# A change to a kernel

A Trainium2 kernel in raw Bass. Each change is traced through the code before it is run; then its result is given, and at the end why.

## The inputs

From the reference program:

~~~python
kernel_name = 'mk_conv_attn_hybrid_d4_conv_nchw1024_r4_e5d30c'
~~~

The reference program's inputs, by name, type and shape:

~~~text
x: float32 [8, 256, 16, 16]
L0_conv_theta_w: float32 [128, 256]
L0_conv_theta_b: float32 [128]
L0_conv_phi_w: float32 [128, 256]
L0_conv_phi_b: float32 [128]
L0_conv_g_w: float32 [128, 256]
L0_conv_g_b: float32 [128]
L0_conv_wz_w: float32 [256, 128]
L0_conv_wz_b: float32 [256]
L0_conv_bn_gamma: float32 [256]
L0_conv_bn_beta: float32 [256]
L1_conv_w1: float32 [64, 256, 1, 1]
L1_conv_peg_w: float32 [64, 1, 3, 3]
L1_conv_peg_b: float32 [64]
L1_conv_w2: float32 [64, 64, 3, 3]
L1_conv_w3: float32 [256, 64, 1, 1]
L1_conv_bn1_g: float32 [64]
L1_conv_bn1_b: float32 [64]
L1_conv_bn1_m: float32 [64]
L1_conv_bn1_v: float32 [64]
L1_conv_bn2_g: float32 [64]
L1_conv_bn2_b: float32 [64]
L1_conv_bn2_m: float32 [64]
L1_conv_bn2_v: float32 [64]
L1_conv_bn3_g: float32 [256]
L1_conv_bn3_b: float32 [256]
L1_conv_bn3_m: float32 [256]
L1_conv_bn3_v: float32 [256]
L2_attn_w_in: float32 [256, 768]
L2_attn_b_in: float32 [768]
L2_attn_w_out: float32 [256, 256]
L2_attn_b_out: float32 [256]
L2_ffn_weight: float32 [256, 256]
L3_attn_w_q: float32 [256, 256]
L3_attn_w_k: float32 [256, 256]
L3_attn_w_v: float32 [256, 256]
L3_attn_w_o: float32 [256, 256]
L3_ffn_We: float32 [8, 256, 256]
L3_ffn_be: float32 [8, 256]
L3_ffn_Wr: float32 [8, 256]
L3_ffn_br: float32 [8]
L3_ffn_Wo: float32 [256, 256]
L3_ffn_bo: float32 [256]
~~~

## The kernel

This version passes the check below. Parts that the changes do not touch are left out, as marked.

~~~python
from contextlib import ExitStack
import concourse.bass as bass
from concourse import mybir
F32 = mybir.dt.float32
BF16 = mybir.dt.bfloat16
I32 = mybir.dt.int32
ALU = mybir.AluOpType
ACT = mybir.ActivationFunctionType
AX = mybir.AxisListType
P = 128
BATCH, CH, IMG = 8, 256, 16
PIX = IMG * IMG
TOK = BATCH * PIX
NC2 = CH // P
INTER = 128
POOLED = PIX // 4
QUART = TOK // 4
WID = 64
PAD = IMG + 2
HEADS, DH = 16, 16
GROUPS = 4
EXPERTS = 8
SLOT = 32
QMAX = 2.0 ** 15 - 1.0
MIN_ABS = 1e-12
ROUND_1 = 1.5 * 2.0 ** 23
ROUND_256 = 1.5 * 2.0 ** 31
SQRT2 = 1.4142135
EPS = 1e-5
MASKED = -1e30
QUARTERS = (2, 0, 3, 1)
def columns(*fields):
    at, out = 0, {}
    for name, width in fields:
        out[name] = (at, width)
        at += width
    return out, at
FIX, FIX_N = columns(("ident", P), ("ones", P), ("stack", P), ("tie", 2 * EXPERTS),
                     ("low_half", 1), ("half_sign", 1), ("half_shift", 1), ("minus_half", 2))
FIXB, FIXB_N = columns(("ident", P), ("tri0", 4 * P), ("tri1", 2 * P))
# ... lines 41 to 45 left out
QUANT = W1["peg_b"][0]
WT, WT_N = columns(("in0", NC2 * 3 * CH), ("out0", NC2 * CH), ("in1", NC2 * 3 * CH), ("out1", NC2 * CH),
                   ("tern", NC2 * CH), ("bv0", CH), ("bo0", CH), ("bq0", NC2), ("bk0", NC2))
WM, WM_N = columns(("We", NC2 * EXPERTS * CH), ("Wr", NC2 * EXPERTS), ("Wo", NC2 * CH), ("be", CH), ("bo", NC2),
                   ("br", 2 * EXPERTS))
UNITS = 3 * GROUPS
RING = 6
OUT_LEAD = 0
BODY = 12
PT_RING = 9
STACKS = 3
LAG = 6
PARTS_OF_MAX = 2
Q_PARTS = (0, 0, 1, 1, 0, 2)
K_PARTS = (0, 1, 0, 1, 2, 0)
STACK = DH * len(Q_PARTS)
MAX_ROWS = PARTS_OF_MAX * HEADS // GROUPS
MAX_AT, BIAS_AT = STACK, STACK + MAX_ROWS
BIAS_ROWS = 6
def attention():
    out = [("S", u, u) for u in range(UNITS)]
    out += [("MS", g, 3 * g + 2) for g in range(GROUPS)]
    out += [("M", g, 3 * g + 4) for g in range(GROUPS)]
    out += [("X", u, u + LAG) for u in range(UNITS)]
    for g in range(GROUPS):
        last = 3 * (g | 1) + LAG
        out += [("O0", g, last + 4), ("O1", g, last + 4), ("OX", g, last + 6)]
    return out
LONG = ("V", "PR", "FF", "E")
FLOW = {
# ... lines 76 to 87 left out
AHEAD = {1: 6, 2: 12}
NORM_AHEAD = {1: {"LNa": 9, "LNb": 10}, 2: {"LNa": 15, "LNb": 16}}
BODIES = [(0, b) for b in range(BATCH)] + [(2, b) for b in range(BATCH)]
def body(stage, batch):
    return BODIES.index((stage - stage % 2, batch))
# ... lines 93 to 107 left out
JOBS = ("S", "M", "X", "OX", "T", "Q", "K", "V", "AT", "PR", "FF", "R", "GT", "GB", "E", "CT")
SETTLED = {"LNa": 2, "MS": 1, "OX": 1, "R": 1, "RT": 3, "E": 1}
def settled(piece):
    return SETTLED.get(piece[0], 0) + (piece[0] == "RT" and piece[3] == 3)
# ... lines 112 to 127 left out
class Counts:
    def __init__(self):
        self.bank, self.after, self.total = {}, {}, {}
        jobs = 0
        for p in in_order("tensor"):
            if p[0] in JOBS:
                self.bank[p] = jobs % RING
                jobs += 1
            self.add(p, [(name, k) for name, k in signals(p, self.bank.get(p)) if name.startswith("bank")])
        for p in in_order("others"):
            self.add(p, [(name, k) for name, k in signals(p, self.bank.get(p)) if not name.startswith("bank")])
    def add(self, piece, signalled):
        for name, k in signalled:
            self.total[name] = self.total.get(name, 0) + k
            self.after[piece, name] = self.total[name]
COUNTS = Counts()
def build(nc, x_in, fix_in, fixb_in, bias_in, w0_in, w1_in, wt_in, wm_in, parts_dram, out):
    ctx = ExitStack()
    with ctx:
        def sb(name, shape, dt=F32, c=ctx):
            return c.enter_context(nc.sbuf_tensor(name, shape, dt))
        def sem(name):
            return ctx.enter_context(nc.semaphore(name))
        ps = ctx.enter_context(nc.psum_tensor("ps", [P, 8, 512], F32))
# ... lines 152 to 155 left out
        X = sb("X", [P, 2 * BATCH, CH])
        def F(name, lo=0, n=None):
            at, w = FIX[name]
            return fix[:, at + lo:at + lo + (w - lo if n is None else n)]
        def FB(name, lo=0, n=None):
            at, w = FIXB[name]
            return fixb[:, at + lo:at + lo + (w - lo if n is None else n)]
        def T(name, lo=0, n=None):
            at, w = WT[name]
            return wt[:, at + lo:at + lo + (w - lo if n is None else n)]
        def M(name, lo=0, n=None):
            at, w = WM[name]
            return wm[:, at + lo:at + lo + (w - lo if n is None else n)]
# ... lines 169 to 179 left out
        folded = sem("folded")
        with ExitStack() as c1:
            def eb(name, shape, dt=F32):
                return sb(name, shape, dt, c1)
            w0 = eb("w0", [P, W0_N])
# ... lines 185 to 215 left out
            r1 = z
            r256 = xc
            n1 = z[:, 0, :]
            n256 = z[:, 1, :]
            h = xc[:, 0, :]
            pre = xc
            x2 = z
            turned_we = (xp[:, 0, :], xp[:, 1, :], ph[:, :])
            turned_be = pool_w[:, 0, 0:NC2 * EXPERTS]
            TURN_BANK = (2, 3, 4, 0, 6, 1, 6, 7)
            FOLD_BANK = (5, 2, 0, 4, 5, 3, 6, 4)
            FOLD_ORDER = (0, 1, 2, 3, 4, 6, 7, 5)
            BE_TURN_BANK, BE_FOLD_BANK = 5, 2
            def expert(e):
                return M("We").rearrange("p (c n) -> p c n", c=NC2)[:, :, e * CH:(e + 1) * CH]
            def A0(name, lo_=0, n=None):
                a_, w_ = W0[name]
                return w0[:, a_ + lo_:a_ + lo_ + (w_ - lo_ if n is None else n)]
            def A1(name, lo_=0, n=None):
                a_, w_ = W1[name]
                return w1[:, a_ + lo_:a_ + lo_ + (w_ - lo_ if n is None else n)]
            cols = iter(range(112))
            def col(n=1):
                c = [next(cols) for _ in range(n)]
                return small[:, c[0]:c[0] + n]
# ... lines 241 to 243 left out
            inv_rs = [col(1), col(1), col(2)]
            inv_g = [col(1), col(1), col(2)]
            mi = [col(1), col(1), col(2)]
            bnb = [col(1), col(1), col(2)]
            pb1 = col(1)
            aff_a = [col(1), col(1), col(2)]
            maxes = [col(8)] + [col(4) for _ in range(3)]
            gmax = [col(1) for _ in range(4)]
            tern_scale, tern_inv = col(1), col(1)
            top = [col(1) for _ in range(4)]
            scl = [col(1) for _ in range(4)]
            isc = [col(1) for _ in range(4)]
            fac = [isc[0], col(1), isc[2], isc[3]]
            facn = col(1), col(1), col(1), col(1)
            fold_turned = sem("fold_turned")
            fold_turned_out = sem("fold_turned_out")
# ... lines 260 to 291 left out
            scale_ready = sem("scale_ready")
            rounded = sem("rounded")
            parts_ready = sem("parts_ready")
            conv_done = sem("conv_done")
            relu_out = sem("relu_out")
            res_added = sem("res_added")
            x2_ready = sem("x2_ready")
            tok_done = sem("tok_done")
            tok_out_dve = sem("tok_out_dve")
            tok_out_act = sem("tok_out_act")
            block = c1.enter_context(nc.Block())
            @block.sync
            def _(sp):
                sp.dma_start(w0[:], w0_in).then_inc(w0_loaded, 16)
                for q in range(4):
                    for c in range(NC2):
                        sp.dma_start(
                            xc[:, c, q * QUART:(q + 1) * QUART].rearrange("p (b n) -> p b n", b=2),
                            x_in[2 * q:2 * q + 2, c * P:(c + 1) * P, :].rearrange("b p n -> p b n"),
                        ).then_inc(x_loaded[q], 16)
                sp.dma_start(fix[:], fix_in).then_inc(fix_loaded, 16)
                sp.dma_start(w1[:], w1_in).then_inc(w1_loaded, 16)
                sp.dma_start(fixb[:], fixb_in.bitcast(BF16)).then_inc(fixb_loaded, 16)
                sp.dma_start(wm[:], wm_in).then_inc(wm_loaded, 16)
                sp.dma_start(wt[:], wt_in).then_inc(wt_loaded, 16)
            @block.gpsimd
            def _(pool):
                pool.memset(hp1[:], 0.0).then_inc(padded_zero, 1)
                pool.memset(hp2[:], 0.0).then_inc(padded_zero, 1)
                pool.wait_ge(fix_loaded, 16)
                pool.wait_ge(bn_ve, 3)
                for k in range(3):
                    pool.tensor_tensor(inv_rs[k], inv_ve[k], F("minus_half", 0, 2 if k == 2 else 1),
                                       ALU.pow).then_inc(bn_pow, 1)
                def z_deviation(o):
                    pool.wait_ge(z_var, o + 1)
                    pool.tensor_tensor(z_rstd[:, o:o + 1], z_ve[:, o:o + 1], F("minus_half", 0, 1), ALU.pow)\
                        .then_inc(z_pow, 1)
                def add_x(o, n):
                    q = QUARTERS[n]
                    pool.wait_ge(z_scaled, 4 * o + n + 1)
                    x_ = x1[:, o, q * QUART:(q + 1) * QUART]
                    pool.tensor_tensor(x_, x_, xc[:, o, q * QUART:(q + 1) * QUART], ALU.add).then_inc(x1_by_pool, 1)
                z_deviation(0)
                add_x(0, 0)
                z_deviation(1)
                add_x(0, 2)
                add_x(1, 0)
                add_x(1, 2)
            @block.tensor
            def _(pe):
                def turn_expert(e):
                    for hh in range(NC2):
                        for c in range(NC2):
                            mm = pe.transpose(ps[:, TURN_BANK[e], hh * CH + c * P:hh * CH + (c + 1) * P],
                                              expert(e)[:, c, hh * P:(hh + 1) * P], F("ident"))
                    mm.then_inc(fold_turned, 1)
                def fold_expert(e):
                    pe.wait_ge(fold_turned_out, e + 1)
                    for c in range(NC2):
                        for hh in range(NC2):
                            mm = pe.matmul(ps[:, FOLD_BANK[e], c * CH:(c + 1) * CH],
                                           turned_we[e % 3][:, hh * CH + c * P:hh * CH + (c + 1) * P],
                                           M("Wo", hh * CH, CH), start=(hh == 0), stop=(hh == 1))
                    mm.then_inc(fold_done, 1)
# ... lines 357 to 388 left out
                for p in range(4):
# ... lines 390 to 392 left out
                    if p % 2:
                        mm.then_inc(turned, 1)
                pe.wait_ge(fold_turned_out, 3)
                pe.wait_ge(folded, 2)
                for hb in range(2):
                    pe.wait_ge(turned_out_act if hb else turned_out_dve, 1)
# ... lines 399 to 409 left out
                for o in range(NC2):
                    for q in range(4):
                        if o == 0 and q == 2:
                            pe.wait_ge(folded, 3)
                        if o == 0 and q == 3:
                            pe.wait_ge(tern_scaled, 1)
                        pe.matmul(ps[:, (6 + 4 * o + q) % 8, :], A0("wz", o * P, P), ys[:, q * QUART:(q + 1) * QUART],
                                  start=True, stop=True).then_inc(z_done, 1)
                def all_max(k, ready):
                    pe.wait_ge(max_ready, ready)
                    pe.matmul(ps[:, 7, 0:P], gmax[k].broadcast_to([P, P]), F("ident"), start=True, stop=True)\
                      .then_inc(max_rows, 1)
# ... lines 422 to 427 left out
                fold_expert(4)
                pe.wait_ge(fold_turned_out, 5)
                turn_expert(6)
                pe.wait_ge(wq_ready, 1)
                for q in range(4):
                    pe.wait_ge(parts_ready, q + 1)
                    if q == 0:
                        pe.wait_ge(fold_turned_out, 6)
                    k = 0
                    for part in (hi, lo):
                        for c in range(NC2):
                            o = c * TOK + q * QUART
                            mm = pe.matmul(ps[:, q, :], w1q[:, c, :], part[:, o:o + QUART], start=(k == 0), stop=(k == 3))
                            k += 1
                    mm.then_inc(conv_done, 1)
                all_max(1, 2)
                pe.wait_ge(folded, 4)
                fold_expert(6)
                pe.wait_ge(scale_ready, 2)
                turn_expert(7)
                for k, (src, wgt) in enumerate(((hp1, dwq), (hp2, w2q))):
                    for q in range(4):
                        pe.wait_ge(parts_ready, 4 + 4 * k + q + 1)
                        if k == 0:
                            pe.wait_ge(folded, min(4 + q, 6))
                            pe.wait_ge(fold_turned_out, 8 if q == 3 else 7)
                        for tap in range(9):
                            dy, dx = divmod(tap, 3)
                            mm = pe.matmul(ps[:, 4 * (1 - k) + q, :], wgt[:, tap, :],
                                           src[:, 2 * q:2 * q + 2, dy:dy + IMG, dx:dx + IMG],
                                           start=(tap == 0), stop=(tap == 8))
                        mm.then_inc(conv_done, 1)
                    all_max(2 + k, 3 + k)
                    if k == 0:
                        fold_expert(7)
                        for c in range(NC2):
# ... lines 464 to 466 left out
                    else:
                        fold_expert(5)
                        pe.wait_ge(fold_turned_out, 9)
                        for c in range(NC2):
                            mm = pe.matmul(ps[0:EXPERTS, BE_FOLD_BANK, 0:CH], turned_be[:, c * EXPERTS:(c + 1) * EXPERTS],
                                           M("Wo", c * CH, CH), start=(c == 0), stop=(c == 1))
                        mm.then_inc(fold_done, 1)
                for q in range(4):
                    pe.wait_ge(parts_ready, 12 + q + 1)
                    for o in range(NC2):
                        n = 2 * q + o
                        if n == 0:
                            pe.wait_ge(folded, 7)
                        if n == 6:
                            pe.wait_ge(folded, 9)
                        pe.matmul(ps[:, (4 + n) % 8, :], w3q[:, o * P:(o + 1) * P], hq3[:, q * QUART:(q + 1) * QUART],
                                  start=True, stop=True).then_inc(conv_done, 1)
                for n in range(8):
                    pe.wait_ge(x2_ready, 2 * (n // 2) + 2)
                    for k in range(2):
                        t = 2 * n + k
                        for c in range(NC2):
                            mm = pe.transpose(ps[:, (4 + n) % 8, k * CH + c * P:k * CH + (c + 1) * P],
                                              x2[:, c, t * P:(t + 1) * P], F("ident"))
                    mm.then_inc(tok_done, 1)
            @block.scalar
            def _(act):
                def expert_turned(e):
                    act.wait_ge(fold_turned, e + 1)
                    act.activation(turned_we[e % 3], ps[:, TURN_BANK[e], :], ACT.Copy).then_inc(fold_turned_out, 1)
                def expert_folded(e):
                    act.wait_ge(fold_done, FOLD_ORDER.index(e) + 1)
                    act.activation(expert(e), ps[:, FOLD_BANK[e], :].rearrange("p (c n) -> p c n", c=NC2),
                                   ACT.Copy).then_inc(folded, 1)
                act.wait_ge(w0_loaded, 16)
                for q in range(4):
                    act.wait_ge(theta_done, q + 1)
                    act.activation(th[:, q * QUART:(q + 1) * QUART], ps[:, q, :], ACT.Identity,
                                   bias=A0("theta_b")).then_inc(theta_out, 1)
                act.wait_ge(phi_done, 1)
                act.activation(ph[:, :], ps[:, 4, :], ACT.Identity, bias=A0("phi_b")).then_inc(phi_out, 1)
                act.wait_ge(w1_loaded, 16)
                act.activation(qsign[:], w1[:, 0:QUANT], ACT.Sign).then_inc(signs, 1)
# ... lines 510 to 517 left out
                act.wait_ge(turned, 2)
                act.activation(at[:, 2:4, :].rearrange("p a n -> p (a n)"), ps[:, 1, :], ACT.Copy).then_inc(turned_out_act, 1)
                yb = ys[:, :].rearrange("p (h k r n) -> p h r k n", h=2, k=2, r=2)
                for hb in range(2):
                    act.wait_ge(y_done, hb + 1)
                    for par in range(2):
                        act.activation(yb[:, hb, par], ps[:, 2 + 2 * par + hb, :].rearrange("p (k n) -> p k n", k=2),
                                       ACT.Copy).then_inc(y_out, 1)
                def scale_z(o, n):
                    sl = slice(QUARTERS[n] * QUART, (QUARTERS[n] + 1) * QUART)
                    act.wait_ge(z_affine, o + 1)
                    act.activation(x1[:, o, sl], ps[:, (6 + 4 * o + QUARTERS[n]) % 8, :], ACT.Identity, scale=z_a[:, o:o + 1],
                                   bias=z_b[:, o:o + 1]).then_inc(z_scaled, 1)
                expert_folded(2)
                for o in range(NC2):
# ... lines 533 to 537 left out
                for q in range(4):
                    sl = slice(q * QUART, (q + 1) * QUART)
                    act.activation(r256[:, :, sl], x1[:, :, sl], ACT.Copy, bias=ROUND_256, scale=isc[0]).then_inc(rounded, 1)
                    act.activation(r1[:, :, sl], x1[:, :, sl], ACT.Copy, bias=ROUND_1, scale=isc[0]).then_inc(rounded, 1)
                expert_folded(3)
                expert_folded(4)
                expert_turned(6)
                for k in range(1, 4):
                    act.wait_ge(scale_ready, k + 1)
                    for q in range(4):
                        sl = slice(q * QUART, (q + 1) * QUART)
                        src = ps[:, q, :] if k == 1 else h[:, sl]
                        act.activation(n256[:, sl], src, ACT.Copy, bias=ROUND_256, scale=fac[k]).then_inc(rounded, 1)
                        if q == 0:
                            act.wait_ge(facn_ready, k)
                        act.activation(n1[:, sl], src, ACT.Copy, bias=ROUND_1, scale=facn[k]).then_inc(rounded, 1)
                    if k == 1:
                        expert_folded(6)
                        expert_turned(7)
                    if k == 2:
                        expert_folded(7)
                        act.wait_ge(fold_turned, 9)
                        act.activation(turned_be, ps[:, BE_TURN_BANK, 0:NC2 * EXPERTS], ACT.Copy).then_inc(fold_turned_out, 1)
                    if k == 3:
                        expert_folded(5)
                        act.wait_ge(fold_done, 9)
                        act.activation(M("be")[0:EXPERTS, :], ps[0:EXPERTS, BE_FOLD_BANK, 0:CH], ACT.Copy).then_inc(folded, 1)
                    if k < 3:
                        for q in range(4):
                            sl = slice(q * QUART, (q + 1) * QUART)
                            act.wait_ge(conv_done, 4 * k + q + 1)
                            act.activation(h[:, sl], ps[:, 4 * (2 - k) + q, :], ACT.Relu, bias=bnb[k - 1],
                                           scale=aff_a[k - 1]).then_inc(relu_out, 1)
                for q in range(4):
                    sl = slice(q * QUART, (q + 1) * QUART)
                    for o in range(NC2):
                        act.wait_ge(res_added, 2 * q + o + 1)
                        act.activation(x2[:, o, sl], pre[:, o, sl], ACT.Relu, bias=bnb[2][:, o:o + 1]).then_inc(x2_ready, 1)
                for n in range(0, 8, 2):
                    act.wait_ge(tok_done, n + 1)
                    act.activation(X[:, 2 * n:2 * n + 2, :].rearrange("p a n -> p (a n)"), ps[:, (4 + n) % 8, :],
                                   ACT.Copy).then_inc(tok_out_act, 1)
            @block.vector
            def _(dve):
                steps = [0]
                def settle(ins):
                    steps[0] += 1
                    ins.then_inc(dve_done, 1)
                    dve.wait_ge(dve_done, steps[0])
# ... lines 587 to 606 left out
                dve.tensor_tensor(gt[:], ps[:, 5, :].rearrange("p (a n) -> p a n", a=4),
                                  A0("g_b").unsqueeze(1).broadcast_to([P, 4, INTER]), ALU.add).then_inc(g_out, 1)
                dve.wait_ge(signs, 1)
                dve.wait_ge(fix_loaded, 16)
                def quantised(name, dst):
                    a_, n_ = W1[name]
                    m_, s_ = qbits[:, a_:a_ + n_], qsign[:, a_:a_ + n_]
                    return dve.tensor_tensor(dst, m_, s_, ALU.mult)
# ... lines 615 to 633 left out
                for k, v_ in enumerate(("v1", "v2", "v3")):
                    dve.tensor_scalar(inv_ve[k], A1(v_), EPS, None, ALU.add).then_inc(bn_ve, 1)
                dve.wait_ge(bn_pow, 3)
                for k in range(3):
# ... lines 638 to 655 left out
                def stats_of(o, quarters):
                    for q in quarters:
                        dve.wait_ge(z_done, 4 * o + q + 1)
                        op = dve.bn_stats(zst[:, o, q, :], ps[:, (6 + 4 * o + q) % 8, :])
                    return op
                def variance(o):
                    settle(dve.bn_aggr(zmv[:, o, :], zst[:, o].rearrange("p a n -> p (a n)")))
                    dve.tensor_scalar(z_ve[:, o:o + 1], zmv[:, o, 1:2], EPS, None, ALU.add).then_inc(z_var, 1)
                def affine_z(o):
                    c = slice(o, o + 1)
                    bias = A0("wz_b", o, 1)
                    settle(dve.tensor_tensor(z_t[:, c], zmv[:, o, 0:1], bias, ALU.add))
                    settle(dve.tensor_tensor(z_t[:, c], bias, z_t[:, c], ALU.subtract))
                    dve.wait_ge(z_pow, o + 1)
                    settle(dve.tensor_tensor(z_a[:, c], z_rstd[:, c], A0("gamma", o, 1), ALU.mult))
                    dve.scalar_tensor_tensor(z_b[:, c], z_t[:, c], z_a[:, c], A0("beta", o, 1), ALU.mult, ALU.add)\
                       .then_inc(z_affine, 1)
                def add_x(o, n):
                    q = QUARTERS[n]
                    dve.wait_ge(z_scaled, 4 * o + n + 1)
                    x_ = x1[:, o, q * QUART:(q + 1) * QUART]
                    settle(dve.tensor_tensor(x_, x_, xc[:, o, q * QUART:(q + 1) * QUART], ALU.add))
                def max_x(o, n):
                    q = QUARTERS[n]
                    if n % 2 == 0:
                        dve.wait_ge(x1_by_pool, 2 * o + n // 2 + 1)
                    return dve.tensor_reduce(maxes[0][:, 4 * o + n:4 * o + n + 1], x1[:, o, q * QUART:(q + 1) * QUART],
                                             AX.X, ALU.max, apply_absolute_value=True)
# ... lines 684 to 700 left out
                def scale_of(k, n, acc_scale=None):
                    dve.wait_ge(max_rows, k + 1)
                    settle(dve.tensor_reduce(top[k], ps[:, 7, 0:P], AX.X, ALU.max))
                    if acc_scale is not None:
                        settle(dve.tensor_tensor(scl[k], top[k], acc_scale, ALU.mult))
                        settle(dve.tensor_scalar(scl[k], scl[k], MIN_ABS, 1.0 / QMAX, ALU.max, ALU.mult))
                    else:
                        settle(dve.tensor_scalar(scl[k], top[k], MIN_ABS, 1.0 / QMAX, ALU.max, ALU.mult))
                    if acc_scale is not None:
                        settle(dve.reciprocal(isc[k], scl[k]))
                        dve.tensor_tensor(fac[k], isc[k], acc_scale, ALU.mult).then_inc(scale_ready, 1)
                    else:
                        dve.reciprocal(isc[k], scl[k]).then_inc(scale_ready, 1)
                    if k:
                        dve.wait_ge(scale_ready, k + 1)
                        dve.tensor_tensor(facn[k], fac[k], F("low_half"), ALU.mult).then_inc(facn_ready, 1)
                def affine_of(k):
                    if k == 3:
                        settle(dve.tensor_scalar(aff_a[2], inv_g[2], scl[k], None, ALU.mult))
                    else:
                        settle(dve.tensor_tensor(aff_a[k - 1], inv_g[k - 1], scl[k], ALU.mult))
                settle(last_max)
                dve.tensor_reduce(gmax[0], maxes[0], AX.X, ALU.max).then_inc(max_ready, 1)
                scale_of(0, 1)
                hi3 = hi.rearrange("p (c n) -> p c n", c=NC2)
                lo3 = lo.rearrange("p (c n) -> p c n", c=NC2)
                for q in range(4):
                    sl = slice(q * QUART, (q + 1) * QUART)
                    dve.wait_ge(rounded, 2 * q + 1)
                    settle(dve.tensor_scalar(hi3[:, :, sl], r256[:, :, sl], ROUND_256, None, ALU.subtract))
                    dve.wait_ge(rounded, 2 * q + 2)
                    dve.scalar_tensor_tensor(lo3[:, :, sl], r1[:, :, sl], ROUND_1, hi3[:, :, sl],
                                             ALU.subtract, ALU.subtract).then_inc(parts_ready, 1)
                dve.wait_ge(padded_zero, 2)
                for k in range(1, 4):
                    for q in range(4):
                        sl = slice(q * QUART, (q + 1) * QUART)
                        if k == 1:
                            dve.wait_ge(conv_done, q + 1)
                            op = dve.tensor_reduce(maxes[k][:, q:q + 1], ps[:, q, :], AX.X, ALU.max,
                                                   apply_absolute_value=True)
                        else:
                            dve.wait_ge(relu_out, 4 * (k - 2) + q + 1)
                            op = dve.tensor_reduce(maxes[k][:, q:q + 1], h[:, sl], AX.X, ALU.max,
                                                   apply_absolute_value=True)
                        if k == 2 and q == 0:
                            settle(dve.tensor_scalar(T("tern"), T("tern"), tern_inv, ROUND_1, ALU.mult, ALU.add))
                            settle(dve.tensor_scalar(T("tern"), T("tern"), ROUND_1, -1.0, ALU.subtract, ALU.max))
                            settle(dve.tensor_scalar(T("tern"), T("tern"), 1.0, tern_scale, ALU.min, ALU.mult))
                    settle(op)
                    dve.tensor_reduce(gmax[k], maxes[k], AX.X, ALU.max).then_inc(max_ready, 1)
                    scale_of(k, 1, scl[0] if k == 1 else None)
                    affine_of(k)
                    for q in range(4):
                        sl = slice(q * QUART, (q + 1) * QUART)
                        dve.wait_ge(rounded, 8 * k + 2 * q + 1)
                        settle(dve.tensor_scalar(n256[:, sl], n256[:, sl], F("half_sign"), F("half_shift"),
                                                 ALU.mult, ALU.add))
                        dve.wait_ge(rounded, 8 * k + 2 * q + 2)
                        if k == 3:
                            dve.tensor_tensor(hq3[:, sl], n1[:, sl], n256[:, sl], ALU.add).then_inc(parts_ready, 1)
                        else:
                            dst = (hp1 if k == 1 else hp2)[:, 2 * q:2 * q + 2, 1:1 + IMG, 1:1 + IMG]
                            shape = "p (b h w) -> p b h w"
                            dve.tensor_tensor(dst, n1[:, sl].rearrange(shape, b=2, h=IMG),
                                              n256[:, sl].rearrange(shape, b=2, h=IMG), ALU.add).then_inc(parts_ready, 1)
                for q in range(4):
                    sl = slice(q * QUART, (q + 1) * QUART)
                    for o in range(NC2):
                        n = 2 * q + o
                        dve.wait_ge(conv_done, 12 + n + 1)
                        dve.scalar_tensor_tensor(pre[:, o, sl], ps[:, (4 + n) % 8, :], aff_a[2][:, o:o + 1], x1[:, o, sl],
                                                 ALU.mult, ALU.add).then_inc(res_added, 1)
                for n in range(1, 8, 2):
                    dve.wait_ge(tok_done, n + 1)
                    dve.tensor_copy(X[:, 2 * n:2 * n + 2, :].rearrange("p a n -> p (a n)"), ps[:, (4 + n) % 8, :])\
                       .then_inc(tok_out_dve, 1)
        with ExitStack() as c2:
            def lb(name, shape, dt=F32):
                return sb(name, shape, dt, c2)
            xn = lb("xn", [P, 2, 2, CH])
            xnT = lb("xnT", [P, 2, NC2, PIX])
            xnT3 = lb("xnT3", [P, 2, NC2, PIX])
# ... lines 784 to 793 left out
            QS = lb("QS", [P, STACKS, HEADS, PIX], BF16)
            KS = lb("KS", [P, STACKS, HEADS, PIX], BF16)
            V = lb("V", [P, STACKS, 2, HEADS, SLOT])
            nmax = lb("nmax", [P, 2, GROUPS, 2, 4])
            nparts = lb("nparts", [P, 2, 2, P], BF16)
            PT = lb("PT", [P, PT_RING, 512])
            OT = lb("OT", [P, 2, PIX])
# ... lines 801 to 815 left out
            def wait(eng, name, piece, less=0):
                value = COUNTS.after.get((piece, name)) if piece else None
                if value is not None and value - less > asked.get((id(eng), name), 0):
                    asked[id(eng), name] = value - less
                    eng.wait_ge(sems[name], value - less)
            def bank_number(piece):
                if piece is None:
                    return None
                return 6 + piece[3] % 2 if piece[0] == "O1" else COUNTS.bank.get(piece)
            def full(eng, piece):
                wait(eng, f"bank_full{bank_number(piece)}", piece)
            def drained(eng, piece, less=0):
                wait(eng, f"bank_drained{bank_number(piece)}", piece, less)
            def bank(piece):
                return ps[:, COUNTS.bank[piece], :]
            def drain(piece):
                return sems[f"bank_drained{COUNTS.bank[piece]}"]
            def flat(ap):
                return ap.rearrange("p a n -> p (a n)")
            def which(stage):
                return stage % 2
            def normT(stage, batch):
                return xnT3[:, batch % 2] if stage == 3 else xnT[:, which(stage)]
            def before(piece, by=1):
                return piece[0], piece[1], piece[2] - by, piece[3]
            def previous(kind, stage, batch, n, by=1):
                at = body(stage, batch) - by
                if at < 0:
                    return None
                s, b = BODIES[at]
                return kind, s + stage % 2, b, n
            def stack(stage, batch):
                return body(stage, batch) % STACKS
            def earlier_unit(kind, stage, batch, n, by, per):
                return previous(kind, stage, batch, (n - by) % per, (by - n + per - 1) // per)
            def pt_slot(piece, unit):
                return (UNITS * body(*piece[1:3]) + unit) % PT_RING
            def rows_of(stage):
                return slice(0, BIAS_AT + (BIAS_ROWS if stage == 0 else 0))
            def sync_piece(sp, piece):
# ... lines 856 to 880 left out
                if kind == "CT":
                    wait(sp, "out_stored", before(piece))
                    drained(sp, piece)
                    sp.dma_start(out[OUT_LEAD + batch:OUT_LEAD + batch + 1, :, :].rearrange("b (c p) n -> p (b c) n", p=P),
# ... lines 885 to 912 left out
            def tensor_piece(pe, piece):
# ... lines 914 to 918 left out
                mm = None
                def turn4(src):
                    for c in range(NC2):
                        for t in range(2):
                            mm = pe.transpose(d[:, c * PIX + t * P:c * PIX + (t + 1) * P],
                                              src[:, t, c * P:(c + 1) * P], F("ident"))
                    return mm
                def rows(w, src):
                    for o in range(NC2):
                        for c in range(NC2):
                            mm = pe.matmul(d[:, o * PIX:(o + 1) * PIX], w[:, c, o], src[:, c, :],
                                           start=(c == 0), stop=(c == 1))
                    return mm
                def toks(w, wstep, w_at, src, width=CH):
                    for t in range(2):
                        for c in range(NC2):
                            mm = pe.matmul(d[:, t * width:(t + 1) * width], src[:, c, t * P:(t + 1) * P],
                                           w[:, c * wstep + w_at:c * wstep + w_at + width],
                                           start=(c == 0), stop=(c == 1))
                    return mm
# ... lines 939 to 1026 left out
                if kind in ("FF", "R"):
                    drained(pe, ("T", stage, batch, 0))
                    if piece == ("R", 3, 0, 0):
                        pe.wait_ge(folded, 9)
                    if kind == "FF":
                        mm = toks(T("tern"), CH, 0, normT(stage, batch))
# ... lines 1033 to 1054 left out
            def turn_by_dim(act, m):
                by_head = T(("in0", "in1")[m]).rearrange("p (c k o h d) -> p c k o h d", c=NC2, k=3, o=NC2, h=P // DH)
                for k, scale in enumerate((DH ** -0.5, 1.0)):
                    for o in range(NC2):
                        act.activation(by_dim[:, m, k, :, o].rearrange("p c (d h) -> p c d h", d=DH),
                                       by_head[:, :, k, o].rearrange("p c h d -> p c d h"),
                                       ACT.Copy, scale=scale).then_inc(turned_by_dim, 1)
            def scalar_piece(act, piece):
                kind, stage, batch, n = piece
                par = batch % 2
                def copy_out(dst):
                    act.activation(dst, bank(piece), ACT.Copy).then_inc(drain(piece), 1)
# ... lines 1067 to 1121 left out
            def pt_free(eng, piece):
                earlier = earlier_unit("X", *piece[1:], PT_RING, UNITS)
                if earlier:
                    full(eng, ("O1", *earlier[1:3], earlier[3] // 3))
# ... lines 1126 to 1129 left out
                def settle(ins):
                    local[0] += 1
                    ins.then_inc(sems["dve_step"], 1)
                    wait(dve, "dve_step", piece, settled(piece) - local[0])
                def rows_of_x():
                    return xt[:, par] if stage == 3 else X[:, 2 * batch:2 * batch + 2, :]
# ... lines 1136 to 1174 left out
                    dve.tensor_tensor(chosen[rows, :], FB("ident", MAX_AT, half)[rows, :],
                                      FB("ident", MAX_AT + half, half)[rows, :], ALU.add).then_inc(sems["own_rows"], 1)
# ... lines 1177 to 1228 left out
                def wide(v):
                    return v.unsqueeze(2).broadcast_to([P, 2, EXPERTS])
                def first_largest(D, one):
                    settle(dve.scalar_tensor_tensor(C, D, 0.0, F("tie").rearrange("p (t e) -> p t e", t=2),
                                                    ALU.is_equal, ALU.mult))
                    settle(dve.tensor_reduce(m, C, AX.X, ALU.max))
                    settle(dve.tensor_tensor(one, C, wide(m), ALU.is_equal))
# ... lines 1236 to 1279 left out
                def _(sp):
                    for k, stacks in enumerate((QS, KS)):
                        for par in range(STACKS):
                            sp.dma_start(stacks[BIAS_AT:BIAS_AT + BIAS_ROWS, par], bias_in[:, k].bitcast(BF16))\
                              .then_inc(bias_loaded, 16)
                    for piece in in_order("others"):
                        sync_piece(sp, piece)
                    sp.wait_ge(sems["out_stored"], COUNTS.total["out_stored"])
                @block.gpsimd
                def _(pool):
                    for piece in in_order("others"):
                        pool_piece(pool, piece)
                @block.tensor
                def _(pe):
                    pe.wait_ge(prepared, 1)
                    both = WT["bq0"][0]
                    pe.matmul(ps[:, 7, 0:2 * NC2], ident_by_dim[:], wt[:, both:both + 2 * NC2], start=True, stop=True)\
                      .then_inc(bias_turned, 1)
                    for piece in in_order("tensor"):
                        tensor_piece(pe, piece)
                @block.scalar
                def _(act):
                    act.wait_ge(wt_loaded, 16)
                    turn_by_dim(act, 0)
                    act.wait_ge(prepared, 3)
                    for piece in in_order("others"):
                        scalar_piece(act, piece)
                @block.vector
                def _(dve):
                    dve.wait_ge(wt_loaded, 16)
                    dve.tensor_copy(ident_by_dim[:].rearrange("p (d h) -> p d h", d=DH),
                                    F("ident").rearrange("p (h d) -> p d h", d=DH)).then_inc(prepared, 1)
                    dve.wait_ge(bias_turned, 1)
                    dve.tensor_scalar(qk_bias[:, 0], ps[:, 7, 0:NC2], DH ** -0.5, None, ALU.mult).then_inc(prepared, 1)
                    dve.tensor_copy(qk_bias[:, 1], ps[:, 7, NC2:2 * NC2]).then_inc(prepared, 1)
                    dve.wait_ge(prepared, 3)
                    for piece in in_order("others"):
                        vector_piece(dve, piece)
def bf16_bits(np, v):
    u = np.ascontiguousarray(v, np.float32).view(np.uint32)
    return ((u + 0x7FFF + (u >> 16 & 1)) >> 16).astype(np.uint16)
def _fixed(np):
    fix = np.zeros((P, FIX_N), np.float32)
    def put(name, v):
        a, n = FIX[name]
        fix[:, a:a + n] = v
# ... lines 1326 to 1330 left out
    put("tie", np.tile(EXPERTS - np.arange(EXPERTS), 2)[None, :])
# ... lines 1332 to 1336 left out
    def putb(name, v):
        a, n = FIXB[name]
        fb[:v.shape[0], a:a + n] = v
    tri = np.where(r[None, :] <= r[:, None], 0.0, MASKED)
    putb("ident", np.eye(P))
    putb("tri0", np.tile(tri, (1, 4)))
    putb("tri1", np.tile(tri, (1, 2)))
    def parts(v):
        out, v = [], np.asarray(v, np.float32)
        for _ in range(3):
            h = (bf16_bits(np, v).astype(np.uint32) << 16).view(np.float32)
            out.append(h)
            v = v - h
        return np.stack(out)
# ... lines 1351 to 1354 left out
    bias = np.zeros((BIAS_ROWS, 2, HEADS, PIX), np.float32)
# ... lines 1356 to 1358 left out
def kernel(**inputs):
# ... lines 1360 to 1365 left out
    def chunks(w):
        return w.reshape(-1, P, w.shape[1]).transpose(1, 0, 2).reshape(P, -1)
    def cols(vec):
        return vec.reshape(-1, P).T
    def twice(a):
        return np.concatenate([a, a], 0)
    def pack(layout, total, **parts):
        buf = np.zeros((P, total), f32)
        for name, a in parts.items():
            at, n = layout[name]
            buf[:, at:at + n] = a
        return buf
# ... lines 1378 to 1400 left out
    wm = pack(WM, WM_N, We=chunks(v["L3_ffn_We"].transpose(2, 0, 1).reshape(CH, EXPERTS * CH)),
              Wr=chunks(v["L3_ffn_Wr"].T), Wo=chunks(v["L3_ffn_Wo"].T), be=be, bo=cols(v["L3_ffn_bo"]),
              br=np.tile(v["L3_ffn_br"], 2)[None, :])
    fix, fixb, bias = _fixed(np)
# ... lines 1405 to 1408 left out
    args = [nc.dram_tensor(n, a.shape, _mybir.dt.from_np(a.dtype), kind="ExternalInput").ap() for n, a in arrays.items()]
    parts_dram = nc.dram_tensor("parts_dram", (2, 3, CH, PIX), _mybir.dt.bfloat16, kind="Internal").ap()
    out = nc.dram_tensor("out_dram", (OUT_LEAD + BATCH, CH, PIX), _mybir.dt.float32, kind="ExternalOutput").ap()
# ... lines 1412 to 1415 left out
~~~

## The check

Each version is built for the chip and then run in the instruction-level simulator with its race detector on. The run must end, and the outputs must be finite and agree with the reference within bounds. A version can fail by a data race, a semaphore race, a deadlock, NaN or inf, wrong values, a read of memory that it has not written, or a refusal by the build. The simulator fills memory that was never written with NaN and refuses most reads of bytes that still belong to an earlier tile.

## Change 1, to the kernel above

~~~diff
--- before.py
+++ after.py
@@ -29,6 +29,7 @@
 EPS = 1e-5
 MASKED = -1e30
 QUARTERS = (2, 0, 3, 1)
+RUNS = ((0, 1), (1, 1), (2, 2), (4, 2), (6, 1), (7, 1))
 def columns(*fields):
     at, out = 0, {}
     for name, width in fields:
@@ -219,7 +220,6 @@
             n256 = z[:, 1, :]
             h = xc[:, 0, :]
             pre = xc
-            x2 = z
             turned_we = (xp[:, 0, :], xp[:, 1, :], ph[:, :])
             turned_be = pool_w[:, 0, 0:NC2 * EXPERTS]
             TURN_BANK = (2, 3, 4, 0, 6, 1, 6, 7)
@@ -228,6 +228,12 @@
             BE_TURN_BANK, BE_FOLD_BANK = 5, 2
             def expert(e):
                 return M("We").rearrange("p (c n) -> p c n", c=NC2)[:, :, e * CH:(e + 1) * CH]
+            def run(r):
+                image, images = RUNS[r]
+                return slice(image * PIX, (image + images) * PIX)
+            def in_bank(r):
+                image, images = RUNS[r]
+                return image // 2, slice(image % 2 * PIX, (image % 2 + images) * PIX)
             def A0(name, lo_=0, n=None):
                 a_, w_ = W0[name]
                 return w0[:, a_ + lo_:a_ + lo_ + (w_ - lo_ if n is None else n)]
@@ -247,7 +253,7 @@
             bnb = [col(1), col(1), col(2)]
             pb1 = col(1)
             aff_a = [col(1), col(1), col(2)]
-            maxes = [col(8)] + [col(4) for _ in range(3)]
+            maxes = [col(8), col(4), col(len(RUNS)), col(len(RUNS))]
             gmax = [col(1) for _ in range(4)]
             tern_scale, tern_inv = col(1), col(1)
             top = [col(1) for _ in range(4)]
@@ -295,10 +301,9 @@
             conv_done = sem("conv_done")
             relu_out = sem("relu_out")
             res_added = sem("res_added")
-            x2_ready = sem("x2_ready")
+            x1_biased = sem("x1_biased")
             tok_done = sem("tok_done")
-            tok_out_dve = sem("tok_out_dve")
-            tok_out_act = sem("tok_out_act")
+            tok_out = sem("tok_out")
             block = c1.enter_context(nc.Block())
             @block.sync
             def _(sp):
@@ -446,15 +451,16 @@
                 pe.wait_ge(scale_ready, 2)
                 turn_expert(7)
                 for k, (src, wgt) in enumerate(((hp1, dwq), (hp2, w2q))):
-                    for q in range(4):
-                        pe.wait_ge(parts_ready, 4 + 4 * k + q + 1)
+                    for r, (image, images) in enumerate(RUNS):
+                        q, place = in_bank(r)
+                        pe.wait_ge(parts_ready, 4 + len(RUNS) * k + r + 1)
                         if k == 0:
                             pe.wait_ge(folded, min(4 + q, 6))
                             pe.wait_ge(fold_turned_out, 8 if q == 3 else 7)
                         for tap in range(9):
                             dy, dx = divmod(tap, 3)
-                            mm = pe.matmul(ps[:, 4 * (1 - k) + q, :], wgt[:, tap, :],
-                                           src[:, 2 * q:2 * q + 2, dy:dy + IMG, dx:dx + IMG],
+                            mm = pe.matmul(ps[:, 4 * (1 - k) + q, place], wgt[:, tap, :],
+                                           src[:, image:image + images, dy:dy + IMG, dx:dx + IMG],
                                            start=(tap == 0), stop=(tap == 8))
                         mm.then_inc(conv_done, 1)
                     all_max(2 + k, 3 + k)
@@ -472,7 +478,7 @@
                                            M("Wo", c * CH, CH), start=(c == 0), stop=(c == 1))
                         mm.then_inc(fold_done, 1)
                 for q in range(4):
-                    pe.wait_ge(parts_ready, 12 + q + 1)
+                    pe.wait_ge(parts_ready, 4 + 2 * len(RUNS) + q + 1)
                     for o in range(NC2):
                         n = 2 * q + o
                         if n == 0:
@@ -482,12 +488,12 @@
                         pe.matmul(ps[:, (4 + n) % 8, :], w3q[:, o * P:(o + 1) * P], hq3[:, q * QUART:(q + 1) * QUART],
                                   start=True, stop=True).then_inc(conv_done, 1)
                 for n in range(8):
-                    pe.wait_ge(x2_ready, 2 * (n // 2) + 2)
+                    pe.wait_ge(res_added, 2 * (n // 2) + 2)
                     for k in range(2):
                         t = 2 * n + k
                         for c in range(NC2):
                             mm = pe.transpose(ps[:, (4 + n) % 8, k * CH + c * P:k * CH + (c + 1) * P],
-                                              x2[:, c, t * P:(t + 1) * P], F("ident"))
+                                              pre[:, c, t * P:(t + 1) * P], F("ident"))
                     mm.then_inc(tok_done, 1)
             @block.scalar
             def _(act):
@@ -544,11 +550,14 @@
                 expert_turned(6)
                 for k in range(1, 4):
                     act.wait_ge(scale_ready, k + 1)
-                    for q in range(4):
-                        sl = slice(q * QUART, (q + 1) * QUART)
-                        src = ps[:, q, :] if k == 1 else h[:, sl]
+                    for r in range(len(RUNS)) if k < 3 else range(4):
+                        sl = run(r) if k < 3 else slice(r * QUART, (r + 1) * QUART)
+                        src = h[:, sl]
+                        if k == 1:
+                            q, place = in_bank(r)
+                            src = ps[:, q, place]
                         act.activation(n256[:, sl], src, ACT.Copy, bias=ROUND_256, scale=fac[k]).then_inc(rounded, 1)
-                        if q == 0:
+                        if r == 0:
                             act.wait_ge(facn_ready, k)
                         act.activation(n1[:, sl], src, ACT.Copy, bias=ROUND_1, scale=facn[k]).then_inc(rounded, 1)
                     if k == 1:
@@ -563,20 +572,18 @@
                         act.wait_ge(fold_done, 9)
                         act.activation(M("be")[0:EXPERTS, :], ps[0:EXPERTS, BE_FOLD_BANK, 0:CH], ACT.Copy).then_inc(folded, 1)
                     if k < 3:
-                        for q in range(4):
-                            sl = slice(q * QUART, (q + 1) * QUART)
-                            act.wait_ge(conv_done, 4 * k + q + 1)
-                            act.activation(h[:, sl], ps[:, 4 * (2 - k) + q, :], ACT.Relu, bias=bnb[k - 1],
+                        for r in range(len(RUNS)):
+                            q, place = in_bank(r)
+                            act.wait_ge(conv_done, 4 + len(RUNS) * (k - 1) + r + 1)
+                            act.activation(h[:, run(r)], ps[:, 4 * (2 - k) + q, place], ACT.Relu, bias=bnb[k - 1],
                                            scale=aff_a[k - 1]).then_inc(relu_out, 1)
-                for q in range(4):
-                    sl = slice(q * QUART, (q + 1) * QUART)
-                    for o in range(NC2):
-                        act.wait_ge(res_added, 2 * q + o + 1)
-                        act.activation(x2[:, o, sl], pre[:, o, sl], ACT.Relu, bias=bnb[2][:, o:o + 1]).then_inc(x2_ready, 1)
-                for n in range(0, 8, 2):
+                            if r < 4:
+                                x_ = x1[:, k - 1, r * QUART:(r + 1) * QUART]
+                                act.activation(x_, x_, ACT.Identity, bias=bnb[2][:, k - 1:k]).then_inc(x1_biased, 1)
+                for n in range(8):
                     act.wait_ge(tok_done, n + 1)
                     act.activation(X[:, 2 * n:2 * n + 2, :].rearrange("p a n -> p (a n)"), ps[:, (4 + n) % 8, :],
-                                   ACT.Copy).then_inc(tok_out_act, 1)
+                                   ACT.Relu).then_inc(tok_out, 1)
             @block.vector
             def _(dve):
                 steps = [0]
@@ -733,17 +740,16 @@
                                              ALU.subtract, ALU.subtract).then_inc(parts_ready, 1)
                 dve.wait_ge(padded_zero, 2)
                 for k in range(1, 4):
-                    for q in range(4):
-                        sl = slice(q * QUART, (q + 1) * QUART)
+                    for r in range(4) if k == 1 else range(len(RUNS)):
                         if k == 1:
-                            dve.wait_ge(conv_done, q + 1)
-                            op = dve.tensor_reduce(maxes[k][:, q:q + 1], ps[:, q, :], AX.X, ALU.max,
+                            dve.wait_ge(conv_done, r + 1)
+                            op = dve.tensor_reduce(maxes[k][:, r:r + 1], ps[:, r, :], AX.X, ALU.max,
                                                    apply_absolute_value=True)
                         else:
-                            dve.wait_ge(relu_out, 4 * (k - 2) + q + 1)
-                            op = dve.tensor_reduce(maxes[k][:, q:q + 1], h[:, sl], AX.X, ALU.max,
+                            dve.wait_ge(relu_out, len(RUNS) * (k - 2) + r + 1)
+                            op = dve.tensor_reduce(maxes[k][:, r:r + 1], h[:, run(r)], AX.X, ALU.max,
                                                    apply_absolute_value=True)
-                        if k == 2 and q == 0:
+                        if k == 2 and r == 0:
                             settle(dve.tensor_scalar(T("tern"), T("tern"), tern_inv, ROUND_1, ALU.mult, ALU.add))
                             settle(dve.tensor_scalar(T("tern"), T("tern"), ROUND_1, -1.0, ALU.subtract, ALU.max))
                             settle(dve.tensor_scalar(T("tern"), T("tern"), 1.0, tern_scale, ALU.min, ALU.mult))
@@ -751,30 +757,30 @@
                     dve.tensor_reduce(gmax[k], maxes[k], AX.X, ALU.max).then_inc(max_ready, 1)
                     scale_of(k, 1, scl[0] if k == 1 else None)
                     affine_of(k)
-                    for q in range(4):
-                        sl = slice(q * QUART, (q + 1) * QUART)
-                        dve.wait_ge(rounded, 8 * k + 2 * q + 1)
+                    before = 8 + 2 * len(RUNS) * (k - 1)
+                    for r in range(len(RUNS)) if k < 3 else range(4):
+                        sl = run(r) if k < 3 else slice(r * QUART, (r + 1) * QUART)
+                        dve.wait_ge(rounded, before + 2 * r + 1)
                         settle(dve.tensor_scalar(n256[:, sl], n256[:, sl], F("half_sign"), F("half_shift"),
                                                  ALU.mult, ALU.add))
-                        dve.wait_ge(rounded, 8 * k + 2 * q + 2)
+                        dve.wait_ge(rounded, before + 2 * r + 2)
                         if k == 3:
                             dve.tensor_tensor(hq3[:, sl], n1[:, sl], n256[:, sl], ALU.add).then_inc(parts_ready, 1)
                         else:
-                            dst = (hp1 if k == 1 else hp2)[:, 2 * q:2 * q + 2, 1:1 + IMG, 1:1 + IMG]
+                            image, images = RUNS[r]
+                            dst = (hp1 if k == 1 else hp2)[:, image:image + images, 1:1 + IMG, 1:1 + IMG]
                             shape = "p (b h w) -> p b h w"
-                            dve.tensor_tensor(dst, n1[:, sl].rearrange(shape, b=2, h=IMG),
-                                              n256[:, sl].rearrange(shape, b=2, h=IMG), ALU.add).then_inc(parts_ready, 1)
+                            dve.tensor_tensor(dst, n1[:, sl].rearrange(shape, b=images, h=IMG),
+                                              n256[:, sl].rearrange(shape, b=images, h=IMG), ALU.add)\
+                               .then_inc(parts_ready, 1)
+                dve.wait_ge(x1_biased, 8)
                 for q in range(4):
                     sl = slice(q * QUART, (q + 1) * QUART)
                     for o in range(NC2):
                         n = 2 * q + o
-                        dve.wait_ge(conv_done, 12 + n + 1)
+                        dve.wait_ge(conv_done, 4 + 2 * len(RUNS) + n + 1)
                         dve.scalar_tensor_tensor(pre[:, o, sl], ps[:, (4 + n) % 8, :], aff_a[2][:, o:o + 1], x1[:, o, sl],
                                                  ALU.mult, ALU.add).then_inc(res_added, 1)
-                for n in range(1, 8, 2):
-                    dve.wait_ge(tok_done, n + 1)
-                    dve.tensor_copy(X[:, 2 * n:2 * n + 2, :].rearrange("p a n -> p (a n)"), ps[:, (4 + n) % 8, :])\
-                       .then_inc(tok_out_dve, 1)
         with ExitStack() as c2:
             def lb(name, shape, dt=F32):
                 return sb(name, shape, dt, c2)
~~~

### Trace

1. The hunks, in order.
 - `RUNS` is new: six runs of images, widths 1, 1, 2, 2, 1, 1.
 - `x2 = z` is removed.
 - `run(r)` and `in_bank(r)` give token slices and (bank, column slice).
 - `maxes[2]` and `maxes[3]` grow from 4 to 6 columns.
 - Semaphores: `x1_biased` and `tok_out` come in; `x2_ready`, `tok_out_dve` and `tok_out_act` go.
 - PE: the 3x3 convolutions for `hp1` (banks 4 to 7) and `hp2` (banks 0 to 3) go by run. The `parts_ready` targets change. The final transposes read `pre` after `res_added`.
 - ACT: rounding for k=1,2 and both ReLUs go by run. An in-place bias of `x1` is added. All eight X copies use Relu.
 - DVE: maxima, rounding waits and padded writes go by run. It waits `x1_biased` 8, the final `conv_done` base changes, and the DVE X copies go.

2. Runs. `in_bank` gives r0 (0, 0:256), r1 (0, 256:512), r2 (1, 0:512), r3 (2, 0:512), r4 (3, 0:256), r5 (3, 256:512). The token slices are 0:256, 256:512, 512:1024, 1024:1536, 1536:1792, 1792:2048. All 2048 tokens are covered once, and no matmul output exceeds one bank.

3. `parts_ready`. k=0 of the split adds 4. DVE k=1 brings it to 10, k=2 to 16 and k=3 to 20. PE waits 5..10 for `hp1`, 11..16 for `hp2`, and 17..20 at the end. Each target equals its producer's count.

4. `conv_done`. The first convolution gives 4, `hp1` 10, `hp2` 16, and the last eight 24. ACT waits `4 + 6*(k-1) + r + 1`: 5..10, then 11..16. DVE waits 17..24. These agree.

5. `rounded`. The first stage gives 8. `before` is 8, 20 and 32 for k=1, 2, 3; ACT adds 12, 12 and 8. For k=2 r=5 DVE waits 31 and 32, and ACT's total there is 32. `relu_out` waits are 1..6 and 7..12 against six increments each. These close too.

6. `maxes`. k=1 writes four of four columns; k=2 and k=3 write six of six, so the reduction into `gmax[k]` reads no unwritten column. The printed `col` calls grow by four within `range(112)`. Lines 241 to 243 are left out, so the exact total cannot be formed.

7. Does the in-place `x1` write meet an old reader? ACT's own `r256` and `r1` reads come earlier: DVE had waited on their `rounded` counts before it signals `scale_ready` 2, and ACT waits for that before its k=1 body. The maxima of x1 precede `scale_ready` 1. ACT writes four quarters of channel chunk 0 at k=1 and of chunk 1 at k=2, eight increments in all. DVE's `dve.wait_ge(x1_biased, 8)` precedes its read of x1. The bias column `k - 1` matches the chunk. The write of `bnb[2]` is in left-out lines.

8. Can DVE stall on that wait? ACT gives the eighth increment inside its k=2 body, before its k=3 rounding, which DVE has already consumed. No cycle forms.

9. Final values. `pre` is now aff*conv + (x1 + bias), and Relu is taken after the transpose, which only moves elements. That equals the old formula. PE's `res_added` target 2, 2, 4, 4, 6, 6, 8, 8 covers both chunks of the quarter holding tokens 256n..256n+255. Bank (4+n)%8 was read by DVE for item n, which the same count covers. ACT Relu reads PSUM and writes fp32 SBUF, which is legal.

10. `pre` aliases `h` through `xc`. DVE writes `pre` only after finishing every k=3 `n256` and `n1` combination, each behind ACT's `rounded` increments, so the reads of `h` are over.

11. Before the split convolutions, are the banks free? For `hp1`, bank 4 has `folded` 4, bank 5 has 5, bank 6 has 6, and bank 7 has `fold_turned_out` 8, now asked at r4 and r5. For `hp2`, `parts_ready` 11 follows all of stage k=1's reads of banks 0 to 3. `all_max` in bank 7 waits for `max_ready`, which follows all six ReLUs of that stage.

12. Within one convolution, may ACT read a bank while PE still writes it? At k=0 of the PE loop, r4 accumulates nine taps into `ps[:, 7, 0:256]` and its last tap makes `conv_done` 9. PE then waits only `parts_ready` 10, `folded` 6 and `fold_turned_out` 8, and writes `ps[:, 7, 256:512]`. ACT waits `conv_done` 9 and reads `ps[:, 7, 0:256]`. No PE wait names `relu_out`, and ACT's wait for r4 does not cover r5's matmuls.

13. Does some other edge order them? `parts_ready` 10 comes from DVE after ACT's k=1 rounding, which precedes the ReLUs on ACT. It orders rounding before r5's matmuls but says nothing of the ReLU of r4. ACT's next target, 10, comes after the r4 read. Nothing separates r5's nine matmuls from that read.

14. Are disjoint columns enough? The Trainium skill's PSUM page says a TensorE write and a ScalarE read in the same bank and 32-partition quadrant collide even at disjoint columns, and that the hardware does not arbitrate. Both accesses use all 128 partitions. `start=True` of r5 clears bits only, so r4's data would otherwise survive.

15. Does the schedule make them meet? ACT finishes all rounding before any ReLU, so for r0 and r1 in bank 4 PE may already be past. Later ACT has one 512-wide ReLU and one x1 bias for r3, then waits for r4. PE goes straight on to r5's nine 256-column matmuls once its parts are ready. DVE had prepared those parts from roundings that end before the first ReLU, so overlap at r4/r5 is likely. The same pair occurs for `hp2` in bank 3, and r0/r1 share bank 0 there.

16. The old code had one full bank per increment: ACT read bank 4+q while PE wrote bank 5+q. The split removes that separation for r0/r1 and r4/r5.

17. Weighing. Counts, shapes, aliases and values close. The fault met first is the unordered PE write and ACT read of one PSUM bank, first possible at r0/r1 in bank 4 and likely at r4/r5 in bank 7. The remaining doubt is whether the check treats disjoint columns of one bank as a conflict. The forecast is a PSUM bank conflict between the convolution matmuls and the ReLU reads.

Verdict before the run: it fails with a data race (chance of passing: 22 in 100).

### Result

The version failed with a data race.

~~~text
PsumBankConflict: PSUM bank conflict (core 0): Activation READ(ps) and the earlier PE WRITE(ps) both use PSUM bank 4, partitions 0-31, and nothing orders them: the earlier instruction is PE instruction #151 and engine Activation is only synchronized with PE instructions through #142.
Prior Instruction I-286 :  PE Matmult out=[dt.float32@ps_set+2304:[[4096, 128], [1, 256]]] in=[dt.bfloat16@hp1_set+362:[[2592, 128], [18, 16], [1, 16]], dt.bfloat16@dwq_set+1024:[[1152, 128], [1, 128]]] start_tensor_calc=False stop_tensor_calc=True tile_size=(128, 128) tile_position=(0, 0)  update:S[conv_done]++1
Current Instruction I-561 : ACT Activation wait:S[conv_done]>=5 out=[dt.float32@xc_set:[[4096, 128], [1, 256]]] in=[dt.float32@ps_set+2048:[[4096, 128], [1, 256]], dt.float32@small_set+26:[[112, 128], [1, 1]], dt.float32@small_set+31:[[112, 128], [1, 1]], 0] func=ActivationFunctionType.Relu  update:S[relu_out]++1
~~~

## Trying a fix

Steps 12 to 17 found it, with the r0/r1 pair met first: I-561 reads `ps` at 2048 after `conv_done` 5, ordered through PE #142, while I-286, #151, writes 2304 in bank 4. ACT must wait for a bank's last run; `hp2` in banks 0 and 3 needs it too.

~~~diff
--- before.py
+++ after.py
@@ -575,5 +575,6 @@
                         for r in range(len(RUNS)):
                             q, place = in_bank(r)
-                            act.wait_ge(conv_done, 4 + len(RUNS) * (k - 1) + r + 1)
+                            last = r + 1 if place.stop < QUART else r
+                            act.wait_ge(conv_done, 4 + len(RUNS) * (k - 1) + last + 1)
                             act.activation(h[:, run(r)], ps[:, 4 * (2 - k) + q, place], ACT.Relu, bias=bnb[k - 1],
                                            scale=aff_a[k - 1]).then_inc(relu_out, 1)
~~~

ACT now asks 6, 6, 7, 8, 10, 10 and then 12, 12, 13, 14, 16, 16, so both matmul runs of a shared bank end before either read. PE's second run waits on rounding, folds and turns that ACT issues before its ReLUs, so no cycle forms. Increments and space stay as they were. The remaining risk is a hidden second fault around the in-place `x1` bias or a left-out line; the printed orderings of both appear sound. Chance of passing: 88 in 100.

The patched version passed the check.

The run confirms that waiting for a bank's last run orders the reads in both convolutions; the patched version was not run on a chip. It is a cure: `last` makes r0 share r1's target and r4 share r5's, with PE and all six ReLUs still going by run. Given up is the overlap of the r0 and r4 ReLUs with the next run's matmuls. The `hp2` half was not tested alone. The printed code shows no further place to mend.

## Why change 1 failed

The deciding rule is that a TensorE write and a ScalarE read need an order whenever they share a bank and a 32-partition quadrant. The Trainium skill's PSUM page states it, and the check applies it. Before the change each `conv_done` increment closed a whole bank. A chip would be harmed whenever the two accesses overlap in time: the page reports `PSUM_COLLISION`, status 1004 and wrong data for the reader.

The trace in hindsight. Steps 12 to 14 decided it, and they hold. The trace worked the argument out on r4/r5; step 17 also gave r0/r1 as "first possible at r0/r1 in bank 4", which is where the message came. The timing talk of step 15 was not needed, since the check asks for an order and not for a meeting in time. The result settles the doubt in step 17: the check does treat disjoint columns of one bank as a conflict. Steps 6 and 7 left the `col` total and the write of `bnb[2]` to left-out lines; the patched version keeps both as they were and passed.

To carry over. When a change splits one PSUM bank's result into several runs with an increment each, check whether the reader of the first part is ordered with the matmuls of the next part in the same bank and quadrant, since disjoint columns do not separate them.
